# A change to a kernel

A Trainium2 kernel in raw Bass. Each change is traced through the code before it is run; then its result is given, and at the end why.

## The inputs

From the reference program:

~~~python
kernel_name = 'mk_vit_tower_d1_tok_img256_r4_1b7fe9'
~~~

The reference program's inputs, by name, type and shape:

~~~text
x: float32 [16, 64, 128, 64]
L0_tok_W: float32 [64, 1152]
L0_attn_Wk: float32 [64, 64]
L0_attn_Wq: float32 [64, 64]
L0_attn_Wv: float32 [64, 64]
L0_attn_Wlr: float32 [64, 1]
L0_attn_blr: float32 [1]
L0_attn_Ws: float32 [2, 64, 64]
L0_attn_bs: float32 [2, 64]
L0_ffn_route_id: int32 [64]
L0_ffn_Wi: float32 [128, 64]
L0_ffn_bi: float32 [128]
L0_ffn_Wr: float32 [2, 16, 128, 128]
L0_ffn_br: float32 [2, 16, 128]
L0_ffn_Ws: float32 [2, 1, 128, 128]
L0_ffn_bs: float32 [2, 1, 128]
L0_ffn_Wo: float32 [64, 128]
L0_ffn_bo: float32 [64]
~~~

## The kernel

This version passes the check below. Parts that the changes do not touch are left out, as marked.

~~~python
from contextlib import ExitStack
import numpy as np
import concourse.bass as bass
from concourse import mybir
F32 = mybir.dt.float32
F32R = mybir.dt.float32r
I32 = mybir.dt.int32
ALU = mybir.AluOpType
ACT = mybir.ActivationFunctionType
AX = mybir.AxisListType
B, C, T, V = 16, 64, 128, 64
D = 64
PATCH, STRIDE = 16, 8
NP = T // STRIDE
NJ = NP // 2
COLS = NJ * V
TILES = COLS // 128
HALF = STRIDE // 2
HID, EXPERTS, LAYERS = 128, 16, 2
GROUPS = 4
GV = V // GROUPS
GC = NP * GV
XW = 2 * D + 1
WE = HID + 1
LR, WD, MAX_ALR, ADAM_EPS, LN_EPS = 1e-3, 0.01, 0.1, 1e-8, 1e-5
PACK = [
# ... lines 27 to 33 left out
AT = {}
_at = 0
for _name, _w in PACK:
    AT[_name] = (_at, _at + _w)
    _at += _w
PACKED = _at
EVEN = [(0, f) for f in range(0, 9, 2)] + [(1, f) for f in range(2, 8, 2)]
ODD = [(0, f) for f in range(1, 9, 2)] + [(1, f) for f in range(1, 9, 2)]
ROUNDS = len(EVEN)
SUMS = 1 + ROUNDS.bit_length() - 1
TAIL_SUMS = SUMS + 1
def dft(part, f, k):
    a = 2 * np.pi * f * k / PATCH
    return (np.cos(a) if part == 0 else -np.sin(a)) / np.sqrt(PATCH)
def fold_table():
    t = np.zeros((128, ROUNDS, 2, HALF + 1))
    for n in range(ROUNDS):
        for parity, (part, f) in enumerate((EVEN[n], ODD[n])):
            for h in range(2):
                for k in range(HALF):
                    t[64 * h:64 * h + 64, n, parity, k] = dft(part, f, HALF * h + k)
            t[:, n, parity, HALF] = sum(dft(part, f, k) for k in range(STRIDE, PATCH))
    t[abs(t) < 1e-12] = 0.0
    return t.astype(np.float32).reshape(128, -1)
FRONT = 4
def steps(eng, lag, unroll, step, front=FRONT, done=0, end=B):
    for i in range(done, front):
        step(i, i % unroll)
    with eng.Fori(0, (end - front) // unroll) as n:
        for k in range(unroll):
            step(n * unroll + front + k, (front + k) % unroll)
    for i in range(end, B + lag):
        step(i, i % unroll)
def real(c, n=B):
    return not isinstance(c, int) or 0 <= c < n
def since(c, first):
    return not isinstance(c, int) or c >= first
def tower(nc, x, tokw, pack, experts, route, out):
    ctx = ExitStack()
    with ctx:
        def sb(name, shape, dt=F32):
            return ctx.enter_context(nc.sbuf_tensor(name, shape, dt))
        def sem(name):
            return ctx.enter_context(nc.semaphore(name))
        hT = sb("hT", [128, B * COLS])
        x_hi = sb("x_hi", [128, B * COLS], F32R)
        x_lo = sb("x_lo", [128, B * COLS], F32R)
        rows = sb("rows", [128, B * COLS])
        W = sb("W", [128, PACKED])
        w = {n: W[:, a:b] for n, (a, b) in AT.items()}
        tokw_sb = hT[:, 0:2 * ROUNDS * (D + HALF + 1)]
        freq_w = tokw_sb[:, 0:2 * ROUNDS * D].rearrange("p (f a o) -> p f a o", a=1, o=D)
        coef = tokw_sb[:, 2 * ROUNDS * D:].rearrange("p (f k a) -> p f k a", k=HALF + 1, a=1)
        p_at = tokw_sb.shape[1]
        terms = hT[:, p_at:p_at + 2 * ROUNDS * HALF * D].rearrange("p (n s k o) -> p n s k o", n=ROUNDS, s=2, o=D)
        t_at = p_at + 2 * ROUNDS * HALF * D
        tails = hT[:, t_at:t_at + 2 * ROUNDS * D].rearrange("p (f o) -> p f o", o=D)
        patch_w = sb("patch_w", [128, HALF, 3, D])
        patch_end = sb("patch_end", [128, 2 * D])
        key_value = hT[:, t_at + tails.shape[1] * D:][:, 0:128]
        z_w = sb("z_w", [128, 2, 2, 128], F32R)
        d_w, q_w, r_w = (sb(n, [128, 2, 128], F32R) for n in ("d_w", "q_w", "r_w"))
        n1_bd = sb("n1_bd", [128, 128])
        logit = sb("logit", [128, B * TILES * 2])
        alr = sb("alr", [128, B * TILES * 2, 1])
        half_b = sb("half_b", [128, 3])
        eps = sb("eps", [128, 1])
        stats = sb("stats", [128, 4, 2, NP])
# ... lines 102 to 108 left out
        arena = sb("arena", [128, 13 * 1024])
        at = [0]
        def scratch(*shape):
            n = int(np.prod(shape))
            a = arena[:, at[0]:at[0] + n]
            at[0] += n
            if len(shape) == 2:
                return a.rearrange("p (a b) -> p a b", b=shape[1])
            if len(shape) == 3:
                return a.rearrange("p (a b c) -> p a b c", b=shape[1], c=shape[2])
            return a
        xb = scratch(2, 2 * NJ, HALF * V)
        odd_s = scratch(2, COLS)
        h_new, cen, xh = (scratch(2, COLS) for _ in range(3))
        sq, xlr = scratch(COLS), scratch(COLS)
# ... lines 124 to 128 left out
        p0, p1, hs, y1 = (scratch(2, COLS) for _ in range(4))
        h2 = scratch(2, NJ, 2 * V)
        at[0] = 0
        x2 = scratch(2, NJ, 2 * V)
        outs = scratch(2, NP * D)
        hid0, hid1 = (scratch(NP * V) for _ in range(2))
        cen2, sq2, xh2 = (scratch(NP, D) for _ in range(3))
        hidF = scratch(2, NP, 2 * V)
        resid = rows
        e1 = LAYERS * (EXPERTS + 1) * WE
        wr = hT[:, 0:e1].rearrange("p (l e n) -> p l e n", l=LAYERS, n=WE)
        e2 = e1 + LAYERS * 2 * GROUPS * WE
        assert e2 <= B * COLS
        wuse = hT[:, e1:e2].rearrange("p (l s n) -> p l s n", l=LAYERS, n=WE)
        bank = [ctx.enter_context(nc.psum_tensor(f"bank{n}", [128, COLS], F32)) for n in range(8)]
        def by(ap, n):
            return ap.rearrange("p (a n) -> p a n", n=n)
        x_in = [sem("x_in0"), sem("x_in1")]
        w_in, tokw_in, wr_in, route_in = sem("w_in"), sem("tokw_in"), sem("wr_in"), sem("route_in")
        zeroed, folded, setup_pe, setup_act, setup_pool = (
            sem(n) for n in ("zeroed", "folded", "setup_pe", "setup_act", "setup_pool"))
        odd_done, even_done, odd_out, added, turned, summed, centred, squared = (
            sem(n) for n in ("odd_done", "even_done", "odd_out", "added", "turned", "summed",
                             "centred", "squared"))
        sq_summed, rooted, rate_done, normed, in_rows, xlr_done, logit_done, back_turned, stored = (
            sem(n) for n in ("sq_summed", "rooted", "rate_done", "normed", "in_rows", "xlr_done",
                             "logit_done", "back_turned", "stored"))
        hi_stored, x_out, ones_set = sem("hi_stored"), sem("x_out"), sem("ones_set")
        kept, split_done = sem("kept"), sem("split_done")
        pool_split = sem("pool_split")
        alr_t, alr_done, tail_done = sem("alr_t"), sem("alr_done"), sem("tail_done")
        z0_done, d_done, z1_done, s0_done, t0_done, s1_done, t1_done = (
            sem(n) for n in ("z0_done", "d_done", "z1_done", "s0_done", "t0_done", "s1_done", "t1_done"))
        m0_done, c0_done, m1_done, c1_done, ss_done, dd_done, dz1_done = (
# ... lines 163 to 171 left out
        summed2, centred2, squared2, sq_summed2, rooted2, rate2_done, normed2, turned2, biased = (
            sem(n) for n in ("summed2", "centred2", "squared2", "sq_summed2", "rooted2", "rate2_done",
                             "normed2", "turned2", "biased"))
        x2_done = sem("x2_done")
        in_done, l1_done, l2_done, h0_ready, h1_ready, hF_ready = (
            sem(n) for n in ("in_done", "l1_done", "l2_done", "h0_ready", "h1_ready", "hF_ready"))
        wo_done, out_added, wuse_ready, route_step = (
            sem(n) for n in ("wo_done", "out_added", "wuse_ready", "route_step"))
        out_dma = [sem("out_dma0"), sem("out_dma1")]
        P_ODD, P_EVEN, P_H, P_X, P_W = bank[0:2], bank[2], bank[3], bank[5], bank[7]
        A_Z0, A_Z1, A_D, A_BACK, A_S0T, A_DZ1T, A_DZ0T, A_G = bank
        R_Z0, R_Q, R_Z1, R_T = bank[0:2], bank[2:4], bank[4], bank[5:7]
        E_O, E_X, E_H = bank[0:2], bank[2:4], bank[4:8]
        xs = x.rearrange("b c (m h t) v -> b h c m (t v)", h=2, t=HALF)
        out_rows = out.rearrange("b (v n) d -> (b v) (n d)", n=NP)
        def cols(tensor, c, n=COLS):
            return tensor[:, bass.ds(c * n, n)]
        def h2_of(k):
            return h2[:, k // 2].rearrange("p j (b v) -> p b j v", b=2)[:, k % 2]
        block = ctx.enter_context(nc.Block())
        @block.sync
        def _(sp):
            def load_x(i, k):
                if since(i, 2):
                    sp.wait_ge(even_done, i - 1)
                for h in range(2):
                    sp.dma_start(xb[64 * h:64 * h + 64, k], xs[bass.ds(i, 1), h].rearrange("o c m n -> c (o m) n")
                                 ).then_inc(x_in[k], 16)
            sp.dma_start(tokw_sb, tokw).then_inc(tokw_in, 16)
            load_x(0, 0)
            sp.dma_start(W[:, :], pack).then_inc(w_in, 16)
            load_x(1, 1)
            sp.dma_start(route_sb[:], route).then_inc(route_in, 16)
            with sp.Fori(1, B // 2) as n:
                for k in range(2):
                    load_x(2 * n + k, k)
            sp.wait_ge(hs_done, -(-e1 // COLS))
            sp.dma_start(hT[:, 0:e1], experts).then_inc(wr_in, 16)
            def store(p, s, row):
                sp.wait_ge(out_added, 2 * p + 2)
                sp.dma_start(out_rows[bass.ds(row, 128), :], outs[:, s]).then_inc(out_dma[s], 16)
            with sp.Fori(0, B // 4) as n:
                for s in range(2):
                    store(2 * n + s, s, n * 256 + s * 128)
            for s in range(2):
                sp.wait_ge(out_dma[s], 16 * (B // 4))
        @block.tensor
        def _(pe):
            mm, tr = nc.tensor.matmul, nc.tensor.transpose
            def product(out, weight, i, stop=True):
                mm(out, weight[1], cols(x_hi, i), start=True, stop=False)
                mm(out, weight[0], cols(x_lo, i), start=False, stop=False)
                return mm(out, weight[0], cols(x_hi, i), start=False, stop=stop)
            pe.wait_ge(w_in, 16)
            mm(P_W[:, 0:64], w["wkt_dd"][0:64], w["w0_dd"][0:64], start=True, stop=True)
            mm(P_W[:, 64:128], w["wkt_dd"][0:64], w["w1_dd"][0:64], start=True, stop=True).then_inc(setup_pe, 1)
            pe.wait_ge(folded, SUMS + 2)
            def tokenize(i, k):
                k = k % 2
                if real(i):
                    pe.wait_ge(x_in[k], 16 * (i - k) + 32)
                    if since(i, 2):
                        pe.wait_ge(added, i - 1)
                    xm = xb[:, k].rearrange("p (j o) (t v) -> p j o t v", o=2, t=HALF)
                    for t in (0, HALF - 1, *range(1, HALF - 1)):
                        lhs = patch_w[:, t, 0:2].rearrange("p a b -> p (a b)")
                        if t < HALF - 1:
                            last = mm(P_ODD[k][:, :], lhs, xm[:, :, 1, t], start=(t == 0), stop=(t == HALF - 2))
                        else:
                            mm(P_ODD[k][:, 0:COLS - V], lhs, xm[:, 0:NJ - 1, 1, t], start=False, stop=False,
                               skip_group_check=True)
                            mm(P_ODD[k][:, COLS - V:], patch_end[:, :], xm[:, NJ - 1, 1, t], start=False,
                               stop=False, skip_group_check=True)
                    last.then_inc(odd_done, 1)
                if real(i - 1):
                    pe.wait_ge(added, i)
                    if since(i, 2):
                        pe.wait_ge(centred, i - 1)
                    for t in range(TILES):
                        last = tr(P_H[:, 128 * t:128 * t + 128], h_new[:, 1 - k, 128 * t:128 * t + 128], w["ident"])
                    last.then_inc(turned, 1)
                if real(i - 2):
                    pe.wait_ge(normed, i - 1)
                    if since(i, 3):
                        pe.wait_ge(stored, i - 2)
                    for t in range(TILES):
                        last = tr(P_X[:, 128 * t:128 * t + 128], xh[:, k, 128 * t:128 * t + 128], w["ident"])
                    last.then_inc(back_turned, 1)
                if real(i):
                    if since(i, 1):
                        pe.wait_ge(odd_out, i)
                    for t in range(HALF):
                        last = mm(P_EVEN[:, :], patch_w[:, t, 1:3].rearrange("p a b -> p (a b)"),
                                  xm[:, :, 0, t], start=(t == 0), stop=(t == HALF - 1))
                    last.then_inc(even_done, 1)
            steps(pe, 1, 2, tokenize)
            pe.wait_ge(added, B)
            pe.wait_ge(setup_pool, 1)
            pe.wait_ge(split_done, 1)
# ... lines 271 to 375 left out
            def route_experts(i, k):
# ... lines 377 to 390 left out
                if real(i - 2):
                    pe.wait_ge(x2_done, i - par)
                    if since(i, 3):
                        pe.wait_ge(h1_ready, 2 * i - 4)
                    xv = x2[:, (k + 2) % 4 // 2].rearrange("p j (b g v) -> p b g j v", b=2, v=GV)[:, par]
                    for b in range(2):
                        hv = E_H[first + b][:, :].rearrange("p (g r j v) -> p r g j v", g=2, r=2, v=GV)
                        for r in range(2):
                            last = mm(hv[:, r], w[f"wi{r}"], xv[:, 2 * b:2 * b + 2], start=True, stop=True)
                        last.then_inc(in_done, 1)
                output(0)
                if real(i - 2):
# ... lines 403 to 422 left out
        @block.scalar
        def _(act):
            f = nc.scalar.activation
            act.wait_ge(setup_pe, 1)
            act.wait_ge(zeroed, 1)
            for h in range(2):
                part = slice(64 * h, 64 * h + 64)
                last = f(z_w[part, 0, :, 64 * h:64 * h + 64], by(P_W[part, 0:128], 64), ACT.Copy)
            last.then_inc(setup_act, 1)
            def tokenize(i, k):
                other = 1 - k
                if real(i - 1):
                    act.wait_ge(centred, i)
                    if since(i, 2):
                        act.wait_ge(sq_summed, i - 1)
                    f(sq, cen[:, other], ACT.Square).then_inc(squared, 1)
                if real(i - 2):
                    act.wait_ge(back_turned, i - 1)
                    f(cols(x_hi, i - 2), P_X[:, :], ACT.Copy).then_inc(hi_stored, 1)
                if real(i - 1):
                    act.wait_ge(sq_summed, i)
                    f(stats[:, 2, other, 0:NJ], stats[:, 1, other, 0:NJ], ACT.Sqrt, bias=eps[:, 0:1], scale=1 / D
                      ).then_inc(rooted, 1)
                if real(i - 2):
                    act.wait_ge(normed, i - 1)
                    f(cols(rows, i - 2), xh[:, k], ACT.Copy).then_inc(in_rows, 1)
                if real(i):
                    act.wait_ge(even_done, i + 1)
                    if since(i, 2):
                        act.wait_ge(added, i - 1)
                    f(odd_s[0:64, k], P_EVEN[0:64, :], ACT.Copy)
                    f(odd_s[64:128, k, 0:COLS - V], P_EVEN[64:128, V:], ACT.Copy).then_inc(odd_out, 1)
            act.wait_ge(setup_pool, 1)
            steps(act, 1, 2, tokenize)
            def learn(i, k):
                other = 1 - k
                if real(i):
                    act.wait_ge(z0_done, i + 1)
                    if since(i, 2):
                        act.wait_ge(s0t_done, i - 1)
                        act.wait_ge(z1_done, i - 1)
                        act.wait_ge(c0_done, i - 1)
                        act.wait_ge(dz0_done, i - 1)
                        act.wait_ge(ss_done, i - 1)
                    f(s0[:, k], A_Z0[:, :], ACT.Silu, bias=w["b0_dd"]).then_inc(s0_done, 1)
                    f(c0[:, k], A_Z0[:, :], ACT.Tanh, bias=half_b[:, 0:1], scale=0.5).then_inc(t0_done, 1)
                if real(i - 1):
                    act.wait_ge(s0t_done, i)
                    if since(i, 3):
                        act.wait_ge(gw_done, i - 2)
                    f(factors[:, other, :, D:2 * D], by(A_S0T[:, :], D), ACT.Copy).then_inc(s0t_out, 1)
                if real(i):
                    act.wait_ge(z1_done, i + 1)
                    if since(i, 2):
                        act.wait_ge(c1_done, i - 1)
                        act.wait_ge(dz1t_done, i - 1)
                    f(s1[:, k], A_Z1[:, :], ACT.Silu, bias=w["b1_dd"]).then_inc(s1_done, 1)
                    f(c1[:, k], A_Z1[:, :], ACT.Tanh, bias=half_b[:, 1:2], scale=0.5).then_inc(t1_done, 1)
                if real(i - 1):
                    f(factors[:, other, :, 0:D], by(cols(rows, i - 1), D), ACT.Copy).then_inc(x_out, 1)
# ... lines 483 to 513 left out
            def route_experts(i, k):
# ... lines 515 to 536 left out
                if par == 1 and real(i):
                    for q in range(2):
                        act.wait_ge(turned2, i + q)
                        if since(i, 5):
                            act.wait_ge(in_done, 2 * i - 6)
                        f(x2[:, k // 2, q * NJ // 2:(q + 1) * NJ // 2].rearrange("p a b -> p (a b)"), E_X[q][:, :],
                          ACT.Copy).then_inc(x2_done, 1)
                if real(i - 2):
                    if since(i, 6):
                        act.wait_ge(wo_done, i - 4 - par)
# ... lines 547 to 559 left out
        def _(dve):
            tt, stt, ts = nc.vector.tensor_tensor, nc.vector.scalar_tensor_tensor, nc.vector.tensor_scalar
            reduce = nc.vector.tensor_reduce
            def each(a):
                return a.rearrange("p (n o) -> p n o", o=1).to_broadcast([128, a.shape[1], D])
            dve.wait_ge(tokw_in, 16)
            wide = [128, 2 * ROUNDS, HALF, D]
            tt(terms.rearrange("p n s k o -> p (n s) k o"), freq_w.to_broadcast(wide),
               coef[:, :, 0:HALF].to_broadcast(wide), ALU.mult).then_inc(folded, 1)
            n = ROUNDS // 2
            while n:
                dve.wait_ge(folded, 1 + (ROUNDS // 2 // n).bit_length() - 1)
                tt(terms[:, 0:n], terms[:, 0:n], terms[:, n:2 * n], ALU.add).then_inc(folded, 1)
                n //= 2
            dve.wait_ge(folded, SUMS)
            even_sum, odd_sum = terms[:, 0, 0], terms[:, 0, 1]
            tt(patch_w[:, :, 1], even_sum, odd_sum, ALU.add)
            tt(patch_w[:, :, 0], even_sum, odd_sum, ALU.subtract)
            tt(patch_end[:, 0:D], even_sum[:, HALF - 1], odd_sum[:, HALF - 1], ALU.subtract)
            tt(patch_end[:, D:], even_sum[:, HALF - 1], odd_sum[:, HALF - 1], ALU.add).then_inc(folded, 1)
            tt(patch_w[:, :, 2], even_sum, odd_sum, ALU.subtract)
            dve.wait_ge(folded, SUMS + 1)
            dve.wait_ge(tail_done, TAIL_SUMS)
            tt(patch_end[64:, D:], patch_end[64:, D:], tails[64:, 0], ALU.add).then_inc(folded, 1)
            dve.wait_ge(route_in, 16)
            nc.vector.tensor_copy(route_f[:, 0], route_sb[:]).then_inc(route_step, 1)
            dve.wait_ge(route_step, 1)
            ts(route_f[:, 1], route_f[:, 0], 0.0, None, ALU.is_ge).then_inc(route_step, 1)
            ts(route_f[:, 2], route_f[:, 0], float(EXPERTS), -1.0, ALU.subtract, ALU.mult).then_inc(route_step, 1)
            dve.wait_ge(route_step, 3)
            stt(route_f[:, 3], route_f[:, 0], float(EXPERTS), route_f[:, 1], ALU.is_lt, ALU.mult).then_inc(route_step, 1)
            dve.wait_ge(route_step, 4)
            tt(route_f[:, 1], route_f[:, 2], route_f[:, 3], ALU.mult).then_inc(route_step, 1)
            dve.wait_ge(route_step, 5)
            ts(route_ix[:], route_f[:, 1], -1.0, float(EXPERTS), ALU.mult, ALU.add).then_inc(route_step, 1)
            dve.wait_ge(setup_act, 1)
            for h in range(2):
                part, at_h = slice(64 * h, 64 * h + 64), slice(64 * h, 64 * h + 64)
                last = tt(z_w[part, 1, :, at_h], by(P_W[part, 0:128], 64), z_w[part, 0, :, at_h], ALU.subtract)
            last.then_inc(split_done, 1)
            dve.wait_ge(setup_pool, 1)
            def tokenize(i, k):
                other = 1 - k
                if real(i - 1):
# ... lines 604 to 640 left out
                        dve.wait_ge(turned, i - 1)
                        dve.wait_ge(kept, i - 1)
                    tt(h_new[:, k], P_ODD[k][:, :], odd_s[:, k], ALU.add).then_inc(added, 1)
            steps(dve, 2, 2, tokenize)
            def learn(i, k):
                other = 1 - k
                def turned_out_of(src, c, half):
                    return tt(dzt[:, half[0], :, half[1] * D:(half[1] + 1) * D], by(src[:, :], D),
                              alr[:, bass.ds(c * 2 * TILES, 2 * TILES), :].to_broadcast([128, 2 * TILES, D]), ALU.mult)
                def twice_derivative(s, c, made, done):
                    stt(c[:, k], s[:, k], 1.0, c[:, k], ALU.subtract, ALU.mult).then_inc(made, 1)
                    dve.wait_ge(made, i + 1)
                    return stt(c[:, k], s[:, k], 1.0, c[:, k], ALU.add, ALU.subtract).then_inc(done, 1)
                if real(i - 2):
                    dve.wait_ge(dz0t_done, i - 1)
                    if since(i, 4):
                        dve.wait_ge(gw_done, i - 3)
                    turned_out_of(A_DZ0T, i - 2, (k, 0)).then_inc(dz0t_out, 1)
                if real(i):
                    dve.wait_ge(t0_done, i + 1)
                    twice_derivative(s0, c0, m0_done, c0_done)
                    dve.wait_ge(t1_done, i + 1)
                    twice_derivative(s1, c1, m1_done, c1_done)
                if real(i - 1):
                    dve.wait_ge(back_done, i)
                    dve.wait_ge(dz1_done, i)
                    stt(dd[:, other], A_BACK[:, :], 0.5, dd[:, other], ALU.mult, ALU.add).then_inc(dy_done, 1)
                if real(i):
                    dve.wait_ge(d_done, i + 1)
                    dve.wait_ge(ss_done, i + 1)
                    tt(dd[:, k], A_D[:, :], dd[:, k], ALU.add).then_inc(dd_done, 1)
                    dve.wait_ge(dd_done, i + 1)
                    dve.wait_ge(c1_done, i + 1)
                    tt(c1[:, k], dd[:, k], c1[:, k], ALU.mult).then_inc(dz1_done, 1)
                if real(i - 1):
                    dve.wait_ge(dz1t_done, i)
                    if since(i, 3):
                        dve.wait_ge(gw_done, i - 2)
                    turned_out_of(A_DZ1T, i - 1, (other, 1)).then_inc(dz1t_out, 1)
# ... lines 680 to 740 left out
            def sum_squares(i):
                dve.wait_ge(squared2, i // 2 + 1)
                reduce(stats[:, 1, 0], sq2, AX.X, ALU.add).then_inc(sq_summed2, 1)
# ... lines 744 to 762 left out
            def route_experts(i, k):
# ... lines 764 to 773 left out
                        dve.wait_ge(biased, (i - 2) // 2)
                    tt(outs[:, s, par * COLS:(par + 1) * COLS], E_O[par][:, :], cols(resid, i - 4), ALU.add
                       ).then_inc(out_added, 1)
                if par == 0 and real(i) and since(i, 2):
                    sum_squares(i)
                    scale_pair(i)
            steps(dve, 4, 4, route_experts, 2 * FRONT)
        @block.gpsimd
        def _(pool):
            tt, ts = nc.gpsimd.tensor_tensor, nc.gpsimd.tensor_scalar
            def across(row, n):
                return row.rearrange("p (a d) -> p a d", a=1).to_broadcast([128, n, D])
            pool.wait_ge(tokw_in, 16)
            tt(tails, freq_w[:, :, 0], coef[:, :, HALF].to_broadcast([128, 2 * ROUNDS, D]), ALU.mult).then_inc(tail_done, 1)
            n = ROUNDS
            while n:
                pool.wait_ge(tail_done, 1 + (ROUNDS // n).bit_length() - 1)
                tt(tails[:, 0:n], tails[:, 0:n], tails[:, n:2 * n], ALU.add).then_inc(tail_done, 1)
                n //= 2
            for buffer in (z_w[:].bitcast(F32), r_w[:].bitcast(F32), n1_bd[:]):
                last = nc.gpsimd.memset(buffer, 0.0)
            last.then_inc(zeroed, 1)
            nc.gpsimd.memset(eps[:], LN_EPS)
            nc.gpsimd.memset(odd_s[:, :, COLS - V:], 0.0)
            pool.wait_ge(w_in, 16)
            ts(half_b[:, 0:2], W[:, AT["b0_dd"][0]:AT["b1_dd"][1]], 0.5, 0.0, ALU.mult, ALU.add)
            ts(half_b[:, 2:3], w["blr"], 0.5, 0.0, ALU.mult, ALU.add)
# ... lines 801 to 804 left out
            pool.wait_ge(pool_split, 3)
            tt(q_w[:, 1], w["wq_bd"], q_w[:, 0], ALU.subtract)
            tt(d_w[:, 1], key_value, d_w[:, 0], ALU.subtract)
            for name in ("ws0", "ws1"):
                last = tt(w[name][:, 0:HID], w[name][:, 0:HID], w["ident"], ALU.add)
            last.then_inc(setup_pool, 1)
            def tokenize(i, k):
                other = 1 - k
                if real(i):
                    pool.wait_ge(added, i + 1)
                    nc.gpsimd.tensor_copy(cols(hT, i), h_new[:, k]).then_inc(kept, 1)
                if real(i - 1):
                    pool.wait_ge(normed, i)
                    if since(i, 2):
                        pool.wait_ge(logit_done, i - 1)
                    tt(by(xlr, D), by(xh[:, other], D), across(w["wlr_row"], NJ), ALU.mult).then_inc(xlr_done, 1)
# ... lines 821 to 823 left out
            def learn(i, k):
                other = 1 - k
                if real(i):
                    pool.wait_ge(s1_done, i + 1)
                    if since(i, 2):
                        pool.wait_ge(dz0_done, i - 1)
                    tt(dd[:, k], s0[:, k], s1[:, k], ALU.add).then_inc(ss_done, 1)
                if real(i - 1):
                    pool.wait_ge(dy_done, i)
                    pool.wait_ge(c0_done, i)
                    if since(i, 3):
                        pool.wait_ge(dz0t_done, i - 2)
                    tt(dz0[:, other], dd[:, other], c0[:, other], ALU.mult).then_inc(dz0_done, 1)
# ... lines 837 to 864 left out
def packed(inputs):
    def f(name):
        return np.asarray(inputs[name])
    eye, zero = np.eye(64, dtype=np.float32), np.zeros((64, 64), np.float32)
    def bd(a):
        return np.block([[a, zero], [zero, a]])
    def down(a):
        return np.concatenate([a, a], 0)
# ... lines 873 to 875 left out
    wi, none = f("L0_ffn_Wi"), np.zeros((D, HID), np.float32)
    parts = {
# ... lines 878 to 882 left out
        "wlr_row": np.tile(wlr.T, (128, 1)),
        "blr": np.tile(f("L0_attn_blr")[None, :], (128, 1)),
# ... lines 885 to 888 left out
        "wot": f("L0_ffn_Wo").T, "bo": np.tile(f("L0_ffn_bo")[None, :], (128, 1)),
# ... lines 890 to 892 left out
    return np.ascontiguousarray(np.concatenate([parts[n] for n, _ in PACK], 1))
def kernel(**inputs):
    import concourse.bacc as bacc
    from concourse.bass_utils import run_bass_kernel_spmd
    tokw = np.asarray(inputs["L0_tok_W"]).reshape(D, 2, 9, C)
    order = [pf for pair in zip(EVEN, ODD) for pf in pair]
    tokw = np.concatenate([tokw[:, part, f].T for part, f in order], 1)
    wr, br = np.asarray(inputs["L0_ffn_Wr"]), np.asarray(inputs["L0_ffn_br"])
    experts = np.zeros((HID, LAYERS, EXPERTS + 1, WE), wr.dtype)
    experts[:, :, :EXPERTS, :HID] = wr.transpose(3, 0, 1, 2)
    experts[:, :, :EXPERTS, HID] = br.transpose(2, 0, 1)
    arrays = {
        "x": np.ascontiguousarray(inputs["x"]),
        "tokw": np.concatenate([np.concatenate([tokw, tokw], 0), fold_table()], 1),
        "pack": packed(inputs),
        "experts": experts.reshape(HID, -1),
        "route": np.ascontiguousarray(inputs["L0_ffn_route_id"]).reshape(1, -1),
    }
    nc = bacc.Bacc("TRN2", target_bir_lowering=False, num_devices=1)
    args = [nc.dram_tensor(n, a.shape, mybir.dt.from_np(a.dtype), kind="ExternalInput").ap()
            for n, a in arrays.items()]
    out = nc.dram_tensor("out", (B, V * NP, D), F32, kind="ExternalOutput").ap()
# ... lines 915 to 918 left out
~~~

## The check

Each version is built for the chip and then run in the instruction-level simulator with its race detector on. The run must end, and the outputs must be finite and agree with the reference within bounds. A version can fail by a data race, a semaphore race, a deadlock, NaN or inf, wrong values, a read of memory that it has not written, or a refusal by the build. The simulator fills memory that was never written with NaN and refuses most reads of bytes that still belong to an earlier tile. The race detector takes semaphore waits and drains, with what follows from them, as order. Queue order serves between TensorE's matmuls and transposes, except in the row-tile case below; on another engine it does not order a compute instruction's write after an earlier compute instruction's read, whatever the distance. It also counts as data races, when nothing orders them, two engines on one PSUM bank and 32-partition quadrant, reads included; two matmuls from different row tiles of one tiling mode into one bank and quadrant; and two Pool instructions in which different Q7 cores both read or both write the same 16 partitions, the cores being counted from each operand's start partition. A wait on an engine's compute instruction covers its earlier compute instructions. Most reads of SBUF or PSUM bytes last written under another tensor's name are refused, padding included.

## Change 1, to the kernel above

~~~diff
--- before.py
+++ after.py
@@ -37,22 +37,18 @@
     AT[_name] = (_at, _at + _w)
     _at += _w
 PACKED = _at
-EVEN = [(0, f) for f in range(0, 9, 2)] + [(1, f) for f in range(2, 8, 2)]
-ODD = [(0, f) for f in range(1, 9, 2)] + [(1, f) for f in range(1, 9, 2)]
-ROUNDS = len(EVEN)
-SUMS = 1 + ROUNDS.bit_length() - 1
-TAIL_SUMS = SUMS + 1
+COEFS = [(0, f) for f in range(PATCH // 2 + 1)] + [(1, f) for f in range(1, PATCH // 2)]
+OUT8 = 128 // len(COEFS)
+FOLDS = D // OUT8
 def dft(part, f, k):
     a = 2 * np.pi * f * k / PATCH
     return (np.cos(a) if part == 0 else -np.sin(a)) / np.sqrt(PATCH)
 def fold_table():
-    t = np.zeros((128, ROUNDS, 2, HALF + 1))
-    for n in range(ROUNDS):
-        for parity, (part, f) in enumerate((EVEN[n], ODD[n])):
-            for h in range(2):
-                for k in range(HALF):
-                    t[64 * h:64 * h + 64, n, parity, k] = dft(part, f, HALF * h + k)
-            t[:, n, parity, HALF] = sum(dft(part, f, k) for k in range(STRIDE, PATCH))
+    t = np.zeros((len(COEFS), OUT8, 2 * STRIDE + 1, OUT8))
+    for n, (part, f) in enumerate(COEFS):
+        of = [dft(part, f, k) for k in range(PATCH)]
+        for o in range(OUT8):
+            t[n, o, :, o] = of[STRIDE:] + of[:STRIDE] + [sum(of[STRIDE - 1:])]
     t[abs(t) < 1e-12] = 0.0
     return t.astype(np.float32).reshape(128, -1)
 FRONT = 4
@@ -81,18 +77,14 @@
         rows = sb("rows", [128, B * COLS])
         W = sb("W", [128, PACKED])
         w = {n: W[:, a:b] for n, (a, b) in AT.items()}
-        tokw_sb = hT[:, 0:2 * ROUNDS * (D + HALF + 1)]
-        freq_w = tokw_sb[:, 0:2 * ROUNDS * D].rearrange("p (f a o) -> p f a o", a=1, o=D)
-        coef = tokw_sb[:, 2 * ROUNDS * D:].rearrange("p (f k a) -> p f k a", k=HALF + 1, a=1)
-        p_at = tokw_sb.shape[1]
-        terms = hT[:, p_at:p_at + 2 * ROUNDS * HALF * D].rearrange("p (n s k o) -> p n s k o", n=ROUNDS, s=2, o=D)
-        t_at = p_at + 2 * ROUNDS * HALF * D
-        tails = hT[:, t_at:t_at + 2 * ROUNDS * D].rearrange("p (f o) -> p f o", o=D)
+        tokw_sb = hT[:, 0:FOLDS * 128 + (2 * STRIDE + 1) * OUT8]
+        table_at = FOLDS * 128
         patch_w = sb("patch_w", [128, HALF, 3, D])
         patch_end = sb("patch_end", [128, 2 * D])
-        key_value = hT[:, t_at + tails.shape[1] * D:][:, 0:128]
+        key_value = hT[:, tokw_sb.shape[1]:tokw_sb.shape[1] + 128]
         z_w = sb("z_w", [128, 2, 2, 128], F32R)
         d_w, q_w, r_w = (sb(n, [128, 2, 128], F32R) for n in ("d_w", "q_w", "r_w"))
+        wi_w = sb("wi_w", [128, 2, 2, 128], F32R)
         n1_bd = sb("n1_bd", [128, 128])
         logit = sb("logit", [128, B * TILES * 2])
         alr = sb("alr", [128, B * TILES * 2, 1])
@@ -129,12 +121,12 @@
         p0, p1, hs, y1 = (scratch(2, COLS) for _ in range(4))
         h2 = scratch(2, NJ, 2 * V)
         at[0] = 0
-        x2 = scratch(2, NJ, 2 * V)
         outs = scratch(2, NP * D)
         hid0, hid1 = (scratch(NP * V) for _ in range(2))
+        hidF = scratch(2, NP, 2 * V)
         cen2, sq2, xh2 = (scratch(NP, D) for _ in range(3))
-        hidF = scratch(2, NP, 2 * V)
         resid = rows
+        x2_hi, x2_lo = (a[:, 0:4 * COLS].rearrange("p (s j n) -> p s j n", s=2, j=NJ) for a in (x_hi, x_lo))
         e1 = LAYERS * (EXPERTS + 1) * WE
         wr = hT[:, 0:e1].rearrange("p (l e n) -> p l e n", l=LAYERS, n=WE)
         e2 = e1 + LAYERS * 2 * GROUPS * WE
@@ -145,6 +137,7 @@
             return ap.rearrange("p (a n) -> p a n", n=n)
         x_in = [sem("x_in0"), sem("x_in1")]
         w_in, tokw_in, wr_in, route_in = sem("w_in"), sem("tokw_in"), sem("wr_in"), sem("route_in")
+        fold_pe = sem("fold_pe")
         zeroed, folded, setup_pe, setup_act, setup_pool = (
             sem(n) for n in ("zeroed", "folded", "setup_pe", "setup_act", "setup_pool"))
         odd_done, even_done, odd_out, added, turned, summed, centred, squared = (
@@ -156,7 +149,7 @@
         hi_stored, x_out, ones_set = sem("hi_stored"), sem("x_out"), sem("ones_set")
         kept, split_done = sem("kept"), sem("split_done")
         pool_split = sem("pool_split")
-        alr_t, alr_done, tail_done = sem("alr_t"), sem("alr_done"), sem("tail_done")
+        alr_t, alr_done = sem("alr_t"), sem("alr_done")
         z0_done, d_done, z1_done, s0_done, t0_done, s1_done, t1_done = (
             sem(n) for n in ("z0_done", "d_done", "z1_done", "s0_done", "t0_done", "s1_done", "t1_done"))
         m0_done, c0_done, m1_done, c1_done, ss_done, dd_done, dz1_done = (
@@ -172,13 +165,14 @@
         summed2, centred2, squared2, sq_summed2, rooted2, rate2_done, normed2, turned2, biased = (
             sem(n) for n in ("summed2", "centred2", "squared2", "sq_summed2", "rooted2", "rate2_done",
                              "normed2", "turned2", "biased"))
-        x2_done = sem("x2_done")
+        x2_hi_done, x2_done = sem("x2_hi_done"), sem("x2_done")
         in_done, l1_done, l2_done, h0_ready, h1_ready, hF_ready = (
             sem(n) for n in ("in_done", "l1_done", "l2_done", "h0_ready", "h1_ready", "hF_ready"))
         wo_done, out_added, wuse_ready, route_step = (
             sem(n) for n in ("wo_done", "out_added", "wuse_ready", "route_step"))
         out_dma = [sem("out_dma0"), sem("out_dma1")]
         P_ODD, P_EVEN, P_H, P_X, P_W = bank[0:2], bank[2], bank[3], bank[5], bank[7]
+        F_SECOND, F_FIRST, F_END = bank[4], bank[6], bank[3]
         A_Z0, A_Z1, A_D, A_BACK, A_S0T, A_DZ1T, A_DZ0T, A_G = bank
         R_Z0, R_Q, R_Z1, R_T = bank[0:2], bank[2:4], bank[4], bank[5:7]
         E_O, E_X, E_H = bank[0:2], bank[2:4], bank[4:8]
@@ -188,6 +182,8 @@
             return tensor[:, bass.ds(c * n, n)]
         def h2_of(k):
             return h2[:, k // 2].rearrange("p j (b v) -> p b j v", b=2)[:, k % 2]
+        def half_of(a, k, q):
+            return a[:, k // 2, q * NJ // 2:(q + 1) * NJ // 2].rearrange("p a b -> p (a b)")
         block = ctx.enter_context(nc.Block())
         @block.sync
         def _(sp):
@@ -222,10 +218,15 @@
                 mm(out, weight[1], cols(x_hi, i), start=True, stop=False)
                 mm(out, weight[0], cols(x_lo, i), start=False, stop=False)
                 return mm(out, weight[0], cols(x_hi, i), start=False, stop=stop)
-            pe.wait_ge(w_in, 16)
-            mm(P_W[:, 0:64], w["wkt_dd"][0:64], w["w0_dd"][0:64], start=True, stop=True)
-            mm(P_W[:, 64:128], w["wkt_dd"][0:64], w["w1_dd"][0:64], start=True, stop=True).then_inc(setup_pe, 1)
-            pe.wait_ge(folded, SUMS + 2)
+            pe.wait_ge(tokw_in, 16)
+            table = tokw_sb[:, table_at:].rearrange("p (k o) -> p k o", o=OUT8)
+            for n in range(FOLDS):
+                weight, at_n = tokw_sb[:, 128 * n:128 * n + 128], slice(n * OUT8, (n + 1) * OUT8)
+                mm(F_END[:, at_n], weight, table[:, 2 * STRIDE], start=True, stop=True)
+                mm(by(F_SECOND[:, :], D)[:, :, at_n], weight, table[:, 0:STRIDE], start=True, stop=True)
+                last = mm(by(F_FIRST[:, :], D)[:, :, at_n], weight, table[:, STRIDE:2 * STRIDE], start=True, stop=True)
+            last.then_inc(fold_pe, 1)
+            pe.wait_ge(folded, 1)
             def tokenize(i, k):
                 k = k % 2
                 if real(i):
@@ -260,11 +261,17 @@
                 if real(i):
                     if since(i, 1):
                         pe.wait_ge(odd_out, i)
+                    if not since(i, 1):
+                        pe.wait_ge(folded, 2)
                     for t in range(HALF):
                         last = mm(P_EVEN[:, :], patch_w[:, t, 1:3].rearrange("p a b -> p (a b)"),
                                   xm[:, :, 0, t], start=(t == 0), stop=(t == HALF - 1))
                     last.then_inc(even_done, 1)
-            steps(pe, 1, 2, tokenize)
+            tokenize(0, 0)
+            pe.wait_ge(w_in, 16)
+            mm(P_W[:, 0:64], w["wkt_dd"][0:64], w["w0_dd"][0:64], start=True, stop=True)
+            mm(P_W[:, 64:128], w["wkt_dd"][0:64], w["w1_dd"][0:64], start=True, stop=True).then_inc(setup_pe, 1)
+            steps(pe, 1, 2, tokenize, done=1)
             pe.wait_ge(added, B)
             pe.wait_ge(setup_pool, 1)
             pe.wait_ge(split_done, 1)
@@ -392,11 +399,14 @@
                     pe.wait_ge(x2_done, i - par)
                     if since(i, 3):
                         pe.wait_ge(h1_ready, 2 * i - 4)
-                    xv = x2[:, (k + 2) % 4 // 2].rearrange("p j (b g v) -> p b g j v", b=2, v=GV)[:, par]
+                    hi, lo = (a[:, (k + 2) % 4 // 2].rearrange("p j (b g v) -> p b g j v", b=2, v=GV)[:, par]
+                              for a in (x2_hi, x2_lo))
                     for b in range(2):
                         hv = E_H[first + b][:, :].rearrange("p (g r j v) -> p r g j v", g=2, r=2, v=GV)
                         for r in range(2):
-                            last = mm(hv[:, r], w[f"wi{r}"], xv[:, 2 * b:2 * b + 2], start=True, stop=True)
+                            mm(hv[:, r], wi_w[:, 1, r], hi[:, 2 * b:2 * b + 2], start=True, stop=False)
+                            mm(hv[:, r], wi_w[:, 0, r], lo[:, 2 * b:2 * b + 2], start=False, stop=False)
+                            last = mm(hv[:, r], wi_w[:, 0, r], hi[:, 2 * b:2 * b + 2], start=False, stop=True)
                         last.then_inc(in_done, 1)
                 output(0)
                 if real(i - 2):
@@ -423,37 +433,38 @@
         @block.scalar
         def _(act):
             f = nc.scalar.activation
+            def tokenize(i, k):
+                other = 1 - k
+                if real(i - 1):
+                    act.wait_ge(centred, i)
+                    if since(i, 2):
+                        act.wait_ge(sq_summed, i - 1)
+                    f(sq, cen[:, other], ACT.Square).then_inc(squared, 1)
+                if real(i - 2):
+                    act.wait_ge(back_turned, i - 1)
+                    f(cols(x_hi, i - 2), P_X[:, :], ACT.Copy).then_inc(hi_stored, 1)
+                if real(i - 1):
+                    act.wait_ge(sq_summed, i)
+                    f(stats[:, 2, other, 0:NJ], stats[:, 1, other, 0:NJ], ACT.Sqrt, bias=eps[:, 0:1], scale=1 / D
+                      ).then_inc(rooted, 1)
+                if real(i - 2):
+                    act.wait_ge(normed, i - 1)
+                    f(cols(rows, i - 2), xh[:, k], ACT.Copy).then_inc(in_rows, 1)
+                if real(i):
+                    act.wait_ge(even_done, i + 1)
+                    if since(i, 2):
+                        act.wait_ge(added, i - 1)
+                    f(odd_s[0:64, k], P_EVEN[0:64, :], ACT.Copy)
+                    f(odd_s[64:128, k, 0:COLS - V], P_EVEN[64:128, V:], ACT.Copy).then_inc(odd_out, 1)
+            act.wait_ge(zeroed, 1)
+            tokenize(0, 0)
             act.wait_ge(setup_pe, 1)
-            act.wait_ge(zeroed, 1)
+            act.wait_ge(setup_pool, 1)
             for h in range(2):
                 part = slice(64 * h, 64 * h + 64)
                 last = f(z_w[part, 0, :, 64 * h:64 * h + 64], by(P_W[part, 0:128], 64), ACT.Copy)
             last.then_inc(setup_act, 1)
-            def tokenize(i, k):
-                other = 1 - k
-                if real(i - 1):
-                    act.wait_ge(centred, i)
-                    if since(i, 2):
-                        act.wait_ge(sq_summed, i - 1)
-                    f(sq, cen[:, other], ACT.Square).then_inc(squared, 1)
-                if real(i - 2):
-                    act.wait_ge(back_turned, i - 1)
-                    f(cols(x_hi, i - 2), P_X[:, :], ACT.Copy).then_inc(hi_stored, 1)
-                if real(i - 1):
-                    act.wait_ge(sq_summed, i)
-                    f(stats[:, 2, other, 0:NJ], stats[:, 1, other, 0:NJ], ACT.Sqrt, bias=eps[:, 0:1], scale=1 / D
-                      ).then_inc(rooted, 1)
-                if real(i - 2):
-                    act.wait_ge(normed, i - 1)
-                    f(cols(rows, i - 2), xh[:, k], ACT.Copy).then_inc(in_rows, 1)
-                if real(i):
-                    act.wait_ge(even_done, i + 1)
-                    if since(i, 2):
-                        act.wait_ge(added, i - 1)
-                    f(odd_s[0:64, k], P_EVEN[0:64, :], ACT.Copy)
-                    f(odd_s[64:128, k, 0:COLS - V], P_EVEN[64:128, V:], ACT.Copy).then_inc(odd_out, 1)
-            act.wait_ge(setup_pool, 1)
-            steps(act, 1, 2, tokenize)
+            steps(act, 1, 2, tokenize, done=1)
             def learn(i, k):
                 other = 1 - k
                 if real(i):
@@ -539,8 +550,7 @@
                         act.wait_ge(turned2, i + q)
                         if since(i, 5):
                             act.wait_ge(in_done, 2 * i - 6)
-                        f(x2[:, k // 2, q * NJ // 2:(q + 1) * NJ // 2].rearrange("p a b -> p (a b)"), E_X[q][:, :],
-                          ACT.Copy).then_inc(x2_done, 1)
+                        f(half_of(x2_hi, k, q), E_X[q][:, :], ACT.Copy).then_inc(x2_hi_done, 1)
                 if real(i - 2):
                     if since(i, 6):
                         act.wait_ge(wo_done, i - 4 - par)
@@ -562,25 +572,64 @@
             reduce = nc.vector.tensor_reduce
             def each(a):
                 return a.rearrange("p (n o) -> p n o", o=1).to_broadcast([128, a.shape[1], D])
-            dve.wait_ge(tokw_in, 16)
-            wide = [128, 2 * ROUNDS, HALF, D]
-            tt(terms.rearrange("p n s k o -> p (n s) k o"), freq_w.to_broadcast(wide),
-               coef[:, :, 0:HALF].to_broadcast(wide), ALU.mult).then_inc(folded, 1)
-            n = ROUNDS // 2
-            while n:
-                dve.wait_ge(folded, 1 + (ROUNDS // 2 // n).bit_length() - 1)
-                tt(terms[:, 0:n], terms[:, 0:n], terms[:, n:2 * n], ALU.add).then_inc(folded, 1)
-                n //= 2
-            dve.wait_ge(folded, SUMS)
-            even_sum, odd_sum = terms[:, 0, 0], terms[:, 0, 1]
-            tt(patch_w[:, :, 1], even_sum, odd_sum, ALU.add)
-            tt(patch_w[:, :, 0], even_sum, odd_sum, ALU.subtract)
-            tt(patch_end[:, 0:D], even_sum[:, HALF - 1], odd_sum[:, HALF - 1], ALU.subtract)
-            tt(patch_end[:, D:], even_sum[:, HALF - 1], odd_sum[:, HALF - 1], ALU.add).then_inc(folded, 1)
-            tt(patch_w[:, :, 2], even_sum, odd_sum, ALU.subtract)
-            dve.wait_ge(folded, SUMS + 1)
-            dve.wait_ge(tail_done, TAIL_SUMS)
-            tt(patch_end[64:, D:], patch_end[64:, D:], tails[64:, 0], ALU.add).then_inc(folded, 1)
+            dve.wait_ge(fold_pe, 1)
+            copy = nc.vector.tensor_copy
+            halves = [(slice(64 * h, 64 * h + 64), slice(HALF * h, HALF * h + HALF)) for h in range(2)]
+            second, first = by(F_SECOND[:, :], D), by(F_FIRST[:, :], D)
+            for part, k in halves:
+                copy(patch_w[part, :, 0], second[part, k])
+                copy(patch_w[part, :, 1], first[part, k])
+                copy(patch_end[part, 0:D], second[part, k.stop - 1])
+            copy(patch_end[0:64, D:], first[0:64, HALF - 1])
+            copy(patch_end[64:128, D:], F_END[64:128, 0:D]).then_inc(folded, 1)
+            for part, k in halves:
+                last = copy(patch_w[part, :, 2], second[part, k])
+            last.then_inc(folded, 1)
+            dve.wait_ge(zeroed, 1)
+            def tokenize(i, k):
+                other = 1 - k
+                if real(i - 1):
+                    total, sq_total, root, rate = (stats[:, n, other, 0:NJ] for n in range(4))
+                    tokens = by(P_H[:, :], D)
+                    dve.wait_ge(turned, i)
+                    if since(i, 3):
+                        dve.wait_ge(centred, i - 2)
+                    reduce(total, tokens, AX.X, ALU.add).then_inc(summed, 1)
+                    dve.wait_ge(summed, i)
+                    if since(i, 3):
+                        dve.wait_ge(squared, i - 2)
+                        dve.wait_ge(normed, i - 2)
+                    stt(by(cen[:, other], D), each(total), -1 / D, tokens, ALU.mult, ALU.add).then_inc(centred, 1)
+                if real(i - 2):
+                    dve.wait_ge(xlr_done, i - 1)
+                    reduce(cols(logit, i - 2, 2 * TILES), by(xlr, D), AX.X, ALU.add).then_inc(logit_done, 1)
+                if real(i - 1):
+                    dve.wait_ge(squared, i)
+                    if since(i, 3):
+                        dve.wait_ge(rooted, i - 2)
+                    reduce(sq_total, by(sq, D), AX.X, ALU.add).then_inc(sq_summed, 1)
+                    dve.wait_ge(rooted, i)
+                    if since(i, 3):
+                        dve.wait_ge(normed, i - 2)
+                    nc.vector.reciprocal(rate, root).then_inc(rate_done, 1)
+                    dve.wait_ge(rate_done, i)
+                    dve.wait_ge(centred, i)
+                    if since(i, 3):
+                        dve.wait_ge(back_turned, i - 2)
+                        dve.wait_ge(in_rows, i - 2)
+                        dve.wait_ge(xlr_done, i - 2)
+                    tt(by(xh[:, other], D), by(cen[:, other], D), each(rate), ALU.mult).then_inc(normed, 1)
+                if real(i - 2):
+                    dve.wait_ge(hi_stored, i - 1)
+                    tt(cols(x_lo, i - 2), P_X[:, :], cols(x_hi, i - 2), ALU.subtract).then_inc(stored, 1)
+                if real(i):
+                    dve.wait_ge(odd_done, i + 1)
+                    dve.wait_ge(odd_out, i + 1)
+                    if since(i, 2):
+                        dve.wait_ge(turned, i - 1)
+                        dve.wait_ge(kept, i - 1)
+                    tt(h_new[:, k], P_ODD[k][:, :], odd_s[:, k], ALU.add).then_inc(added, 1)
+            tokenize(0, 0)
             dve.wait_ge(route_in, 16)
             nc.vector.tensor_copy(route_f[:, 0], route_sb[:]).then_inc(route_step, 1)
             dve.wait_ge(route_step, 1)
@@ -597,51 +646,7 @@
                 part, at_h = slice(64 * h, 64 * h + 64), slice(64 * h, 64 * h + 64)
                 last = tt(z_w[part, 1, :, at_h], by(P_W[part, 0:128], 64), z_w[part, 0, :, at_h], ALU.subtract)
             last.then_inc(split_done, 1)
-            dve.wait_ge(setup_pool, 1)
-            def tokenize(i, k):
-                other = 1 - k
-                if real(i - 1):
-                    total, sq_total, root, rate = (stats[:, n, other, 0:NJ] for n in range(4))
-                    tokens = by(P_H[:, :], D)
-                    dve.wait_ge(turned, i)
-                    if since(i, 3):
-                        dve.wait_ge(centred, i - 2)
-                    reduce(total, tokens, AX.X, ALU.add).then_inc(summed, 1)
-                    dve.wait_ge(summed, i)
-                    if since(i, 3):
-                        dve.wait_ge(squared, i - 2)
-                        dve.wait_ge(normed, i - 2)
-                    stt(by(cen[:, other], D), each(total), -1 / D, tokens, ALU.mult, ALU.add).then_inc(centred, 1)
-                if real(i - 2):
-                    dve.wait_ge(xlr_done, i - 1)
-                    reduce(cols(logit, i - 2, 2 * TILES), by(xlr, D), AX.X, ALU.add).then_inc(logit_done, 1)
-                if real(i - 1):
-                    dve.wait_ge(squared, i)
-                    if since(i, 3):
-                        dve.wait_ge(rooted, i - 2)
-                    reduce(sq_total, by(sq, D), AX.X, ALU.add).then_inc(sq_summed, 1)
-                    dve.wait_ge(rooted, i)
-                    if since(i, 3):
-                        dve.wait_ge(normed, i - 2)
-                    nc.vector.reciprocal(rate, root).then_inc(rate_done, 1)
-                    dve.wait_ge(rate_done, i)
-                    dve.wait_ge(centred, i)
-                    if since(i, 3):
-                        dve.wait_ge(back_turned, i - 2)
-                        dve.wait_ge(in_rows, i - 2)
-                        dve.wait_ge(xlr_done, i - 2)
-                    tt(by(xh[:, other], D), by(cen[:, other], D), each(rate), ALU.mult).then_inc(normed, 1)
-                if real(i - 2):
-                    dve.wait_ge(hi_stored, i - 1)
-                    tt(cols(x_lo, i - 2), P_X[:, :], cols(x_hi, i - 2), ALU.subtract).then_inc(stored, 1)
-                if real(i):
-                    dve.wait_ge(odd_done, i + 1)
-                    dve.wait_ge(odd_out, i + 1)
-                    if since(i, 2):
-                        dve.wait_ge(turned, i - 1)
-                        dve.wait_ge(kept, i - 1)
-                    tt(h_new[:, k], P_ODD[k][:, :], odd_s[:, k], ALU.add).then_inc(added, 1)
-            steps(dve, 2, 2, tokenize)
+            steps(dve, 2, 2, tokenize, done=1)
             def learn(i, k):
                 other = 1 - k
                 def turned_out_of(src, c, half):
@@ -774,6 +779,10 @@
                         dve.wait_ge(biased, (i - 2) // 2)
                     tt(outs[:, s, par * COLS:(par + 1) * COLS], E_O[par][:, :], cols(resid, i - 4), ALU.add
                        ).then_inc(out_added, 1)
+                if par == 1 and real(i):
+                    for q in range(2):
+                        dve.wait_ge(x2_hi_done, i + q)
+                        tt(half_of(x2_lo, k, q), E_X[q][:, :], half_of(x2_hi, k, q), ALU.subtract).then_inc(x2_done, 1)
                 if par == 0 and real(i) and since(i, 2):
                     sum_squares(i)
                     scale_pair(i)
@@ -783,18 +792,11 @@
             tt, ts = nc.gpsimd.tensor_tensor, nc.gpsimd.tensor_scalar
             def across(row, n):
                 return row.rearrange("p (a d) -> p a d", a=1).to_broadcast([128, n, D])
-            pool.wait_ge(tokw_in, 16)
-            tt(tails, freq_w[:, :, 0], coef[:, :, HALF].to_broadcast([128, 2 * ROUNDS, D]), ALU.mult).then_inc(tail_done, 1)
-            n = ROUNDS
-            while n:
-                pool.wait_ge(tail_done, 1 + (ROUNDS // n).bit_length() - 1)
-                tt(tails[:, 0:n], tails[:, 0:n], tails[:, n:2 * n], ALU.add).then_inc(tail_done, 1)
-                n //= 2
+            nc.gpsimd.memset(odd_s[:, :, COLS - V:], 0.0)
+            nc.gpsimd.memset(eps[:], LN_EPS)
             for buffer in (z_w[:].bitcast(F32), r_w[:].bitcast(F32), n1_bd[:]):
                 last = nc.gpsimd.memset(buffer, 0.0)
             last.then_inc(zeroed, 1)
-            nc.gpsimd.memset(eps[:], LN_EPS)
-            nc.gpsimd.memset(odd_s[:, :, COLS - V:], 0.0)
             pool.wait_ge(w_in, 16)
             ts(half_b[:, 0:2], W[:, AT["b0_dd"][0]:AT["b1_dd"][1]], 0.5, 0.0, ALU.mult, ALU.add)
             ts(half_b[:, 2:3], w["blr"], 0.5, 0.0, ALU.mult, ALU.add)
@@ -805,6 +807,10 @@
             pool.wait_ge(pool_split, 3)
             tt(q_w[:, 1], w["wq_bd"], q_w[:, 0], ALU.subtract)
             tt(d_w[:, 1], key_value, d_w[:, 0], ALU.subtract)
+            wi = W[:, AT["wi0"][0]:AT["wi1"][1]]
+            nc.gpsimd.tensor_copy(wi_w[:, 0].rearrange("p r n -> p (r n)"), wi).then_inc(pool_split, 1)
+            pool.wait_ge(pool_split, 4)
+            tt(wi_w[:, 1].rearrange("p r n -> p (r n)"), wi, wi_w[:, 0].rearrange("p r n -> p (r n)"), ALU.subtract)
             for name in ("ws0", "ws1"):
                 last = tt(w[name][:, 0:HID], w[name][:, 0:HID], w["ident"], ALU.add)
             last.then_inc(setup_pool, 1)
@@ -894,16 +900,17 @@
 def kernel(**inputs):
     import concourse.bacc as bacc
     from concourse.bass_utils import run_bass_kernel_spmd
-    tokw = np.asarray(inputs["L0_tok_W"]).reshape(D, 2, 9, C)
-    order = [pf for pair in zip(EVEN, ODD) for pf in pair]
-    tokw = np.concatenate([tokw[:, part, f].T for part, f in order], 1)
+    tokw = np.asarray(inputs["L0_tok_W"]).reshape(D, 2, PATCH // 2 + 1, C)
+    tokw = np.stack([tokw[:, part, f] for part, f in COEFS], 1).reshape(FOLDS, OUT8, len(COEFS), C)
+    tokw = tokw.transpose(2, 1, 0, 3)
+    tokw = np.concatenate([tokw, tokw], 3).reshape(128, -1)
     wr, br = np.asarray(inputs["L0_ffn_Wr"]), np.asarray(inputs["L0_ffn_br"])
     experts = np.zeros((HID, LAYERS, EXPERTS + 1, WE), wr.dtype)
     experts[:, :, :EXPERTS, :HID] = wr.transpose(3, 0, 1, 2)
     experts[:, :, :EXPERTS, HID] = br.transpose(2, 0, 1)
     arrays = {
         "x": np.ascontiguousarray(inputs["x"]),
-        "tokw": np.concatenate([np.concatenate([tokw, tokw], 0), fold_table()], 1),
+        "tokw": np.concatenate([tokw, fold_table()], 1),
         "pack": packed(inputs),
         "experts": experts.reshape(HID, -1),
         "route": np.ascontiguousarray(inputs["L0_ffn_route_id"]).reshape(1, -1),
~~~

### Trace

1. The hunks in order.
- Constants: `COEFS`, `OUT8`, `FOLDS` and a new `fold_table`.
- Buffers: `tokw_sb` is 1160 columns of `hT`, `key_value` follows it, `wi_w` is new, and `terms` and `tails` go.
- Arena: `x2` leaves and `hidF` moves. `x2_hi`/`x2_lo` alias `x_hi`/`x_lo`.
- Semaphores: `fold_pe` and `x2_hi_done` arrive, `tail_done` goes. Banks 4, 6 and 3 get `F_` names.
- PE: fold matmuls, an early `tokenize(0, 0)`, a later P_W product, and three matmuls per `wi` product.
- ACT: early `tokenize(0, 0)`, a moved `setup_pool` wait, `x2_hi` writes.
- DVE: copies out of PSUM, early `tokenize(0, 0)`, `x2_lo` subtraction.
- Pool: memsets reordered, tail sums removed, `wi_w` split added.
- Host: `tokw` layout.

2. Fold shapes. `COEFS` has 9+7=16 entries, so `OUT8`=8 and `FOLDS`=8. The table reshapes from (16,8,17,8) to 128x136. Host `tokw` is (n, o, fold, 2C), giving 128x1024 with partition n*8+o, the same as the table's. Total is 1160, the width of `tokw_sb`. Each fold computes out[c,k,8*fold+o'] as the sum over n of W times dft, since the table is diagonal in o. The layout holds.

3. Fold values. Old slot 1 was even+odd, which is k; old slot 0 was even-odd, which is k+8 because dft(f,k+8) = (-1)^f dft(f,k). `of[STRIDE:]` sits first and feeds F_SECOND; `of[:STRIDE]` feeds F_FIRST. The old upper `patch_end[64:, D:]` was k=7 plus the sum of 8..15; the new `sum(of[STRIDE - 1:])` is 7..15. The lower half uses k=3 through `first[0:64, HALF - 1]`. `k.stop - 1` gives 3 and 7. Values agree.

4. Fold matmuls in PSUM. Each out view is [128,8,8] with step 64 in one 512-column bank; F_END takes 64 columns. Does repeated `start=True` damage earlier folds? The Trainium skill's PSUM page says it clears bits, not data, and nothing accumulates across folds. DVE reads after `fold_pe`. F_END is bank 3 = P_H, which PE rewrites only after `added` >= 1, later than every DVE fold copy. Banks 4 and 6 are unused in printed tokenize; 7 is P_W.

5. Is `patch_w` ready in time? `folded` 1 covers slots 0 and 1 and `patch_end`; odd matmuls read `0:2`. The even product reads slot 2 and waits `folded` 2 at i=0, which serves all later i on PE. DVE writing slot 2 during odd matmuls touches other bytes. Closed.

6. Startup cycle? PE: tokw_in, folds, `folded` 1, x_in[0] 32, odd, `folded` 2, even, then w_in and P_W. ACT: zeroed, even_done 1, odd_out 1, then setup_pe and setup_pool. DVE: fold_pe, two folded increments, zeroed, odd_done 1, odd_out 1, added 1, then route_in and setup_act. Printed Pool setup waits only on w_in and itself. PE tokenize(1) needs `added` 1 and `odd_out` 1, both available. `done=1` resumes at 1, so no chip repeats. No cycle.

7. The removed DVE wait on `setup_pool`: what did it order? Pool reads `key_value` at hT[1160:1288] and later overwrites hT[1024:1536] at i=2. Queue order does not cover that. Pool waits `added` >= 3 there; DVE's added 2 follows its `setup_act` wait, and ACT's setup_act follows its `setup_pool` wait. The chain closes it. At i=0 Pool writes hT[0:512] after `added` 1, which follows `fold_pe` and so all PE reads of `tokw_sb`; PE had waited tokw_in, so the DMA is ordered too. The key_value writer is in left-out lines; its bytes lie outside the DMA's range.

8. Memsets. `odd_s` and `eps` now precede the `zeroed` increment. ACT waits zeroed before writing `odd_s`; DVE waits it before reading. ACT reads `eps` at step 1. `half_b` and q/d weights stay under `setup_pool`, held by ACT before learn. P_W: ACT reads after setup_pe, DVE after setup_act, PE reuses bank 7 after split_done.

9. `wi_w`: the Pool copy makes `pool_split` 4, provided left-out lines reach 3 as the existing wait implies, and the subtraction waits 4 before reading the rounded half. PE waits setup_pool before learn. `wi` spans wi0 to wi1; the PACK order is left out, as is W's size. Growth is 2 KiB and the total cannot be formed.

10. `x2_hi` aliasing. View: 2*8*128 = 2048 = 4*COLS. i=1 writes x_hi columns 0..1023, i=3 the next 1024. Could retrieval still read chips 0..3? ACT waits `turned2` i+q, a PE increment that the printed structure places in the experts stage after retrieval; its lines are left out. `x2_lo` follows through `x2_hi_done`, which takes PE's reads along.

11. Counts. i=1: ACT makes x2_hi_done 1, 2; DVE waits 1, 2 and makes x2_done 1, 2; PE at i=2 and 3 waits 2. i=9: waits 9, 10; PE at 10 waits 10. i=15: 15, 16; PE at 17 waits 16. Slot reuse at i=5: ACT waits in_done >= 4, both chips of slot 0 consumed, and DVE inherits it.

12. E_X banks 2 and 3. DVE reads E_X[q] only after ACT finished that q; ACT may then read the other bank. PE's next transpose follows its step-2 wait on x2_done, now a DVE increment covering both readers. DVE takes one PSUM and one SBUF input, legal. Could DVE's step-i output block it? It needs PE step i, which needs x2_done from the previous odd step only. No cycle in printed lines.

13. Expert matmuls. Per r: hi*low-weight start, lo*hi-weight, hi*hi-weight stop; operands are all F32R and N=256. The r=1 start clears the bank's bits after r=0 has stopped, so no partial sum is lost.

14. Arena. New offsets: outs 0, hid0 2048, hid1 3072, hidF 4096, cen2 8192, sq2 9216, xh2 10240 to 11264, under 13312. If the left-out lines start `p0` at 0, h2 is 4096:6144, below cen2; hidF is written later than the old hid0/hid1 that lay there. The exact retrieval offsets are left out.

15. Weighing: no printed line yields a fault. The riskiest access is DVE's new read of E_X with the write into `x2_lo`, closed by `dve.wait_ge(x2_hi_done, i + q)` and PE's `x2_done` wait. Left-out arena offsets leave some doubt. The forecast is a pass.

Verdict before the run: it passes the check (chance of passing: 86 in 100).

### Result

The version passed the check.

## Why change 1 passed

A near version failed with a data race:

~~~text
RaceCondition: Single-core race (core 0)
WRITE(arena) without proper synchronization with prior op WRITE(arena) which is Pool instruction #5, but this WRITE is only synchronized with Pool instructions through #4.
Prior Instruction I-2829 :  PL Memset out=[dt.float32@arena_set+8640:[[13312, 128], [512, 2], [1, 64]]] mode=Const constant=0 
Current Instruction I-1394 : ACT Activation wait:S[even_done]>=1 out=[dt.float32@arena_set+8192:[[13312, 64], [1, 512]]] in=[dt.float32@bank2_set:[[512, 64], [1, 512]], 0, 1, 0] func=ActivationFunctionType.Copy 
~~~

From that version to this one:

~~~diff
--- before.py
+++ after.py
@@ -124,6 +124,6 @@
         outs = scratch(2, NP * D)
         hid0, hid1 = (scratch(NP * V) for _ in range(2))
+        hidF = scratch(2, NP, 2 * V)
         cen2, sq2, xh2 = (scratch(NP, D) for _ in range(3))
-        hidF = scratch(2, NP, 2 * V)
         resid = rows
         x2_hi, x2_lo = (a[:, 0:4 * COLS].rearrange("p (s j n) -> p s j n", s=2, j=NJ) for a in (x_hi, x_lo))
@@ -457,7 +457,8 @@
                     f(odd_s[0:64, k], P_EVEN[0:64, :], ACT.Copy)
                     f(odd_s[64:128, k, 0:COLS - V], P_EVEN[64:128, V:], ACT.Copy).then_inc(odd_out, 1)
+            act.wait_ge(zeroed, 1)
             tokenize(0, 0)
             act.wait_ge(setup_pe, 1)
-            act.wait_ge(zeroed, 1)
+            act.wait_ge(setup_pool, 1)
             for h in range(2):
                 part = slice(64 * h, 64 * h + 64)
~~~

The place that could most easily have broken is chip 0's early `tokenize(0, 0)` on ScalarE. Its copy `f(odd_s[0:64, k], P_EVEN[0:64, :], ACT.Copy)` writes all 512 columns. Pool's `nc.gpsimd.memset(odd_s[:, :, COLS - V:], 0.0)` clears the last 64 of each slot. For slot 0 both cover arena columns 8640 to 8703 on partitions 0 to 63, since 8192 + 448 = 8640.

The passing version puts `act.wait_ge(zeroed, 1)` ahead of that call. The odd_s memset stands before the memset that carries `zeroed`, and the check's rule is that a wait on an engine's compute instruction covers its earlier compute instructions.

The near version had the `zeroed` wait only after `tokenize(0, 0)` and `setup_pe`. The even_done wait did not order the memset. The message names this pair: I-2829, Pool #5, against I-1394, ACT waiting on `even_done`, synchronised only through #4.

The same hunk adds `act.wait_ge(setup_pool, 1)` before `setup_act`. It replaces the waits removed from ACT and DVE: through `setup_act` it puts Pool's read of `key_value` before DVE's later `added`, and so before Pool overwrites those hT columns. No run shows that wait missing by itself.

The deciding rule comes from the check and the message. On the chip, a memset landing late would zero part of odd_s (not run).

The trace in hindsight. The forecast was right. Step 8 decided it: the odd_s memset precedes `zeroed`, and ACT waits before writing. Step 7 rightly followed the moved `setup_pool` wait through `setup_act`. Steps 7, 9, 10, 12 and 14 rested partly on left-out lines: the key_value writer, the earlier pool_split increments and the space total, the `turned2` producer, the bank 2 and 3 transposes, and the retrieval offsets. The pass settles for the simulator that the build has room and that these accesses are ordered there. The closing step ranked the E_X read as riskiest; the near version's reported fault was the odd_s write.

To carry over. When the first trip of a loop is hoisted above setup waits, list every buffer that trip writes or reads and check that the wait on its initialising memset moves ahead of it too, including memsets that overlap only part of the write.
